# A change to a kernel

A Trainium2 kernel in raw Bass. Each change is traced through the code before it is run; then its result is given, and at the end why.

## The inputs

From the reference program:

~~~python
kernel_name = 'mk_adaln_ffn_d2_seqx_r8_5d6784'
~~~

The reference program's inputs, by name, type and shape:

~~~text
x: float32 [128, 32, 512]
cond_128: float32 [128, 128]
fside_S_0: float32 [32]
L0_cond_W0: float32 [128, 128]
L0_cond_b0: float32 [128]
L0_cond_W1: float32 [128, 128]
L0_cond_b1: float32 [128]
L0_cond_W2: float32 [128, 8]
L0_cond_b2: float32 [8]
L0_cond_weight: float32 [8, 32, 32, 1]
L0_cond_bias_k: float32 [8, 32]
L0_ffn_W_up: float32 [512, 512]
L0_ffn_gate_w: float32 [4, 512]
L0_ffn_expert_bias: float32 [4]
L0_ffn_lora_A: float32 [4, 8, 512]
L0_ffn_lora_B: float32 [4, 512, 8]
L1_cond_weight: float32 [32, 8, 9]
L1_cond_c_weight: float32 [32, 128]
L1_ffn_W_base: float32 [512, 512]
L1_ffn_b_base: float32 [512]
L1_ffn_W_gate: float32 [8, 512]
L1_ffn_A: float32 [8, 16, 512]
L1_ffn_B: float32 [8, 512, 16]
~~~

## The kernel

This version passes the check below. Parts that the changes do not touch are left out, as marked.

~~~python
from contextlib import ExitStack
import concourse.bass as bass
from concourse import mybir
ALU = mybir.AluOpType
ACT = mybir.ActivationFunctionType
AX_X = mybir.AxisListType.X
F32 = mybir.dt.float32
F32R = mybir.dt.float32r
U32 = mybir.dt.uint32
P = 128
B = 128
C = 32
H = 512
SPT = P // C
NT = B // SPT
NQ = 4
NM = H // NQ
KC = H // P
E0, R0 = 4, 8
Z0 = E0 * R0
E1, R1 = 8, 16
KATT = 8
TAPS = 9
GROUPS = 4
GC = C // GROUPS
SLOTS = TAPS + NQ - 1
PAD = NM + 2
HALF = H // 2
L0W = H + Z0 + E0
L1W = HALF + P + E1
XQ = 16 * SPT
EARLY = 4 * P
REST = 3
LOWEST = -3.4028234663852886e38
def adaln_ffn(nc, x, cond, fside, W0, b0, W1, b1, W2, b2, wmix, bias_k, w_up, gate_w,
# ... lines 36 to 38 left out
    rows_dram = nc.dram_tensor("agg_rows", [B * C], F32, kind="Internal").ap()
    with ExitStack() as ctx:
        def sb(name, shape, dt=F32):
            return ctx.enter_context(nc.sbuf_tensor(name, shape, dt))
        def sem(name):
            return ctx.enter_context(nc.semaphore(name))
        def bank(name, banks=1):
            return ctx.enter_context(nc.psum_tensor(name, [P, banks, 512], F32))
        ps_mix, ps_conv, ps_turn, ps_ct = (bank(n) for n in ("ps_mix", "ps_conv", "ps_turn", "ps_ct"))
        ps_up, ps_base = bank("ps_up", 2), bank("ps_base", 2)
# ... lines 49 to 54 left out
        wup_raw, wbase_raw = sb("wup_raw", [P, NQ, H]), sb("wbase_raw", [P, KC, H])
        ga_raw, a1_raw, g1_raw = sb("ga_raw", [Z0 + E0, H]), sb("a1_raw", [P, H]), sb("g1_raw", [E1, H])
        lb_raw, b1m_raw = sb("lb_raw", [P, E0, NQ, R0]), sb("b1m_raw", [P, E1, NQ, R1])
        ident = sb("ident", [P, P])
# ... lines 59 to 70 left out
        biasT = sb("biasT", [P, B])
# ... lines 72 to 74 left out
        up_hi, up_lo = sb("up_hi", [P, KC, L0W], F32R), sb("up_lo", [P, KC, L0W], F32R)
        base_hi = sb("base_hi", [P, NQ, 2, L1W], F32R)
        base_lo = sb("base_lo", [P, NQ, 2, L1W], F32R)
        lb_w, lb_tmp = sb("lb_w", [3 * Z0, H], F32R), sb("lb_tmp", [3 * Z0, H], F32R)
        b1_hi, b1_lo = sb("b1_hi", [P, H], F32R), sb("b1_lo", [P, H], F32R)
        taps = sb("taps", [C, GROUPS, GC, TAPS + 2 * (NQ - 1)])
        taps_q = sb("taps_q", [C, SLOTS, C, NQ])
        conv_hi, conv_lo = sb("conv_hi", [P, SLOTS, C], F32R), sb("conv_lo", [P, SLOTS, C], F32R)
        wmix_rep = sb("wmix_rep", [C, KATT, SPT, C])
# ... lines 84 to 89 left out
        y32, y_hi, y_lo = sb("y32", [P, KC, P]), sb("y_hi", [P, KC, P], F32R), sb("y_lo", [P, KC, P], F32R)
        gl0, m80, ix0 = sb("gl0", [P, 8]), sb("m80", [P, 8]), sb("ix0", [P, 8], U32)
        zm = sb("zm", [P, 3, Z0])
        zT = sb("zT", [3 * Z0, P], F32R)
        x1p = sb("x1p", [P, NQ, NM])
        x1b = sb("x1b", [P, 2, H])
        xq = sb("xq", [P, SPT, PAD])
        xq_hi, xq_lo = sb("xq_hi", [P, SPT, PAD], F32R), sb("xq_lo", [P, SPT, PAD], F32R)
        c32, c_hi, c_lo = sb("c32", [P, SPT, NM]), sb("c_hi", [P, NQ, P], F32R), sb("c_lo", [P, NQ, P], F32R)
# ... lines 99 to 103 left out
        ot = sb("ot", [P, 2, H])
        in_cond, in_mlp = sem("in_cond"), [sem(f"in_mlp{n}") for n in range(3)]
        in_mix, in_bias, in_ctx, in_conv = sem("in_mix"), sem("in_bias"), sem("in_ctx"), sem("in_conv")
        in_rows, in_b1 = sem("in_rows"), sem("in_b1")
        in_up, in_base = [sem("in_up0"), sem("in_up1")], sem("in_base")
        in_small0, in_a1, in_fside, in_gate = sem("in_small0"), sem("in_a1"), sem("in_fside"), sem("in_gate")
        x_in = [sem("x_in0"), sem("x_in1")]
        rows_out, rows_in = sem("rows_out"), [sem("rows_in0"), sem("rows_in_rest")]
        xq_in, stored = sem("xq_in"), [sem("stored0"), sem("stored1")]
# ... lines 113 to 121 left out
        aggb_ready, ctx_ready, attb_ready = sem("aggb_ready"), sem("ctx_ready"), sem("attb_ready")
# ... lines 123 to 125 left out
        wmix_copied, lane_copied, lb_copied, b1_copied = (sem("wmix_copied"), sem("lane_copied"),
                                                          sem("lb_copied"), sem("b1_copied"))
        fill_done, fill_hi, fill_lo = sem("fill_done"), sem("fill_hi"), sem("fill_lo")
        prod_done, gsum_done, mixw_done = sem("prod_done"), sem("gsum_done"), sem("mixw_done")
        mix_done, y32_done, yhi_done, ylo_done = sem("mix_done"), sem("y32_done"), sem("yhi_done"), sem("ylo_done")
        up_done, gate0_step, z_ready, zt_done, zT_ready = (sem("up_done"), sem("gate0_step"), sem("z_ready"),
                                                           sem("zt_done"), sem("zT_ready"))
        upgate_done, basegate_done = sem("upgate_done"), sem("basegate_done")
        lb_done, x1_done, x1b_done = sem("lb_done"), sem("x1_done"), sem("x1b_done")
        xqhi_done, xqlo_done, ct_done = sem("xqhi_done"), sem("xqlo_done"), sem("ct_done")
        conv_done, c32_done, chi_done, clo_done = sem("conv_done"), sem("c32_done"), sem("chi_done"), sem("clo_done")
        base_done, gate1_step, m81_ready, e2_ready, hw_done = (sem("base_done"), sem("gate1_step"), sem("m81_ready"),
                                                               sem("e2_ready"), sem("hw_done"))
        zhi_done, slots_ready = sem("zhi_done"), sem("slots_ready")
        ht_done, hthi_done, htlo_done = sem("ht_done"), sem("hthi_done"), sem("htlo_done")
        delta_done, out_done = sem("delta_done"), sem("out_done")
        fills = []
# ... lines 143 to 148 left out
        LB_FILL = len(fills)
        fills.append(((lb_copied, 1), [lb_rep[:, q].rearrange("m a e r -> m (a e r)")
                                        for q in range(NQ)], NQ, NM, None, None))
        fills.append(((in_gate, 16), [g1_raw[:, q:H:NQ] for q in range(NQ)], NQ, E1,
                      base_hi[:, :, 0, HALF + P:L1W], base_lo[:, :, 0, HALF + P:L1W]))
        for q in range(NQ):
            fills.append(((in_base, 32), [wbase_raw[:, dc, q:H:NQ] for dc in range(KC)], KC, P,
                          base_hi[:, q, :, 0:HALF].rearrange("m j (k d) -> m j k d", k=2),
                          base_lo[:, q, :, 0:HALF].rearrange("m j (k d) -> m j k d", k=2)))
        fills.append(((in_a1, 16), [a1_raw[:, q:H:NQ] for q in range(NQ)], NQ, P,
                      base_hi[:, :, 0, HALF:HALF + P], base_lo[:, :, 0, HALF:HALF + P]))
        fills.append(((b1_copied, 1), [b1m_t[:, q].rearrange("m e r -> m (e r)") for q in range(NQ)], NQ, NM,
                      b1_hi[:].rearrange("p (m q) -> p q m", q=NQ), b1_lo[:].rearrange("p (m q) -> p q m", q=NQ)))
        NF = len(fills)
        NF0 = LB_FILL + 1
        NF1, NF2 = NF0 + 1, NF0 + 1 + NQ
        bank_of = [ps_up[:, 0], ps_up[:, 1], ps_base[:, 0], ps_base[:, 1], ps_ct[:, 0], ps_turn[:, 0],
                   ps_mix[:, 0, SLOTS * C:], ps_base[:, 0], ps_base[:, 1], ps_ct[:, 0], ps_conv[:, 0],
                   ps_base[:, 0], ps_base[:, 1]]
        bank_free = [None, None, None, None, (wmix_ready, 1), None,
                     (y32_done, 1), (fill_lo, 3), (fill_lo, 4), (fill_lo, 5), (ctx_ready, 1),
                     (fill_lo, 8), (fill_lo, 9)]
        assert len(bank_of) == len(bank_free) == NF
        def fill_bank(n, parts=P):
            _, _, cnt, width, hi, _ = fills[n]
            v = bank_of[n][0:parts, 0:cnt * width].rearrange("p (k d) -> p k d", k=cnt)
            if hi is not None and len(hi.shape) == 4:
                v = v.rearrange("p (j k) d -> p j k d", j=2)
            return v
        def once(tile):
            return not isinstance(tile, int) or 0 <= tile < NT
        def after(eng, sem, count):
            if not isinstance(count, int) or count > 0:
                eng.wait_ge(sem, count)
        FIRST, LAST = 4, NT - 2
        STEPS = NT + 2
        def iterate(eng, body):
            for i in range(FIRST):
                body(i, i % 2)
            with eng.Fori(FIRST // 2, LAST // 2) as pair:
                body(pair * 2, 0)
                body(pair * 2 + 1, 1)
            for i in range(LAST, STEPS):
                body(i, i % 2)
        def pair_count(i, par, off):
            return (i + (off - (par + off) % 2)) * 8 + 16
        def position_major(c):
            return c[:].rearrange("m p (b o) -> m b p o", b=SPT)
        block = ctx.enter_context(nc.Block())
        @block.sync
        def _(sp):
            def load_x(t, par):
                sp.dma_start(xt[:, par], x_rows[bass.ds(t * P, P), :]).then_inc(x_in[par], 16)
            def load_base(half):
                k2 = slice(half * KC // 2, (half + 1) * KC // 2)
                sp.dma_start(wbase_raw[:, k2], w_base.rearrange("(k p) h -> p k h", p=P)[:, k2])\
                    .then_inc(in_base, 16)
            sp.dma_start(cond_s[:], cond).then_inc(in_cond, 16)
            sp.dma_start(W0_s[:], W0).then_inc(in_mlp[0], 16)
            sp.dma_start(b0_s[:], b0.rearrange("(p a) -> p a", a=1)).then_inc(in_mlp[0], 16)
            sp.dma_start(W1_s[:], W1).then_inc(in_mlp[1], 16)
            sp.dma_start(b1_s[:], b1.rearrange("(p a) -> p a", a=1)).then_inc(in_mlp[1], 16)
            sp.dma_start(W2_s[:], W2).then_inc(in_mlp[2], 16)
            sp.dma_start(b2_s[:], b2.partition_broadcast(P)).then_inc(in_mlp[2], 16)
            sp.dma_start(biask_s[:], bias_k).then_inc(in_bias, 16)
            sp.dma_start(wmix_s[:], wmix.rearrange("k o i a -> o k (i a)")).then_inc(in_mix, 16)
# ... lines 215 to 235 left out
            def body(i, par):
                if once(i):
                    sp.wait_ge(x1_done, i + 1)
                    after(sp, xqlo_done, i)
                    for b in range(SPT):
                        sp.dma_start(xq[:, b, 1:1 + NM], x1p[b * C:(b + 1) * C]).then_inc(xq_in, 16)
                    if not isinstance(i, int) or i + 2 < NT:
                        load_x(i + 2, par)
                if isinstance(i, int) and i < REST:
                    part = (B * C - EARLY) // REST
                    cols = slice(EARLY + i * part, B * C if i == REST - 1 else EARLY + (i + 1) * part)
                    sp.dma_start(rows[:, cols], rows_dram[cols].partition_broadcast(P)).then_inc(rows_in[1], 16)
                if once(i - 2):
                    sp.wait_ge(out_done, i - 1)
                    sp.dma_start(out_rows[bass.ds((i - 2) * P, P), :], ot[:, par]).then_inc(stored[par], 16)
            iterate(sp, body)
            for par in range(2):
                sp.wait_ge(stored[par], 16 * (NT // 2))
        @block.gpsimd
        def _(pool):
            pool.memset(ident[:], 0.0).then_inc(ident_zero, 1)
            pool.wait_ge(ident_zero, 1)
            pool.affine_select(out=ident[:], in_=ident[:], compare_op=ALU.not_equal, fill=1.0, base=0,
                               pattern=[[-1, P]], channel_multiplier=1).then_inc(ident_ready, 1)
            pool.dma_start(ga_raw[0:Z0], lora_a.rearrange("e r h -> (e r) h")).then_inc(in_small0, 16)
            pool.dma_start(ga_raw[Z0:Z0 + E0], gate_w).then_inc(in_small0, 16)
            pool.dma_start(lb_raw[:].rearrange("m e q r -> m e (q r)"),
# ... lines 263 to 269 left out
            def make_prod(t):
                after(pool, gsum_done, t * 2)
                pool.tensor_tensor(prod[:], wmix_t[:], att_b[:, bass.ds(t, 1), :].to_broadcast([P, C, KATT]),
                                   ALU.mult).then_inc(prod_done, 1)
# ... lines 274 to 280 left out
            make_prod(1)
            pool.dma_start(b1m_raw[:].rearrange("m e q r -> m e (q r)"),
                           bb1.rearrange("e (m q) r -> m e (q r)", q=NQ)).then_inc(in_b1, 16)
            pool.wait_ge(y32_done, 1)
            pool.wait_ge(yhi_done, 1)
            pool.tensor_tensor(y_lo[:], y32[:], y_hi[:], ALU.subtract).then_inc(ylo_done, 1)
            pool.wait_ge(in_b1, 16)
            pool.tensor_copy(b1m_t[:], b1m_raw[:].rearrange("m e q r -> m q e r")).then_inc(b1_copied, 1)
            def body(i, par):
                if once(i - 1):
                    pool.wait_ge(xqhi_done, i)
                    pool.wait_ge(xq_in, i * XQ)
                    pool.tensor_tensor(xq_lo[:], xq[:], xq_hi[:], ALU.subtract).then_inc(xqlo_done, 1)
                if once(i + 2):
                    make_prod(i + 2)
                if once(i + 1):
                    pool.wait_ge(y32_done, i + 2)
                    pool.wait_ge(yhi_done, i + 2)
                    pool.tensor_tensor(y_lo[:], y32[:], y_hi[:], ALU.subtract).then_inc(ylo_done, 1)
                if isinstance(i, int) and i == 0:
                    pool.wait_ge(in_rows, 32)
                if once(i):
                    pool.wait_ge(x1_done, i + 1)
                    after(pool, out_done, i - 1)
                    pool.tensor_tensor(x1b[:, par].rearrange("p (m q) -> p m q", q=NQ),
                                       x1p[:].rearrange("p q m -> p m q"),
                                       bbase_s[:].rearrange("p (m q) -> p m q", q=NQ),
                                       ALU.add).then_inc(x1b_done, 1)
            iterate(pool, body)
        @block.scalar
        def _(act):
            act.wait_ge(ident_ready, 1)
            act.activation(h1T[:, 0:1], ident[:, 0:1], ACT.Gelu).then_inc(table_loaded, 1)
            act.wait_ge(in_mlp[0], 32)
            act.wait_ge(mlp_done, 1)
# ... lines 316 to 320 left out
            act.activation(ex[:, 0:1], ident[:, 0:1], ACT.Exp).then_inc(table_loaded, 1)
            def high_part(n):
                act.wait_ge(fill_done, n + 1)
                if n == LB_FILL:
                    v = fill_bank(n, 3 * Z0)
                    act.activation(lb_w[0:2 * Z0].rearrange("p (k d) -> p k d", k=NQ), v[0:2 * Z0],
                                   ACT.Copy).then_inc(fill_hi, 1)
                    act.activation(lb_tmp[2 * Z0:].rearrange("p (k d) -> p k d", k=NQ), v[2 * Z0:],
                                   ACT.Copy).then_inc(fill_hi, 1)
                else:
                    act.activation(fills[n][4], fill_bank(n), ACT.Copy).then_inc(fill_hi, 1)
            def y_high(t):
                act.wait_ge(y32_done, t + 1)
                act.activation(y_hi[:], y32[:], ACT.Copy).then_inc(yhi_done, 1)
            act.wait_ge(att_step, 3)
            act.wait_ge(table_loaded, 2)
            act.activation(ex[:], lg[:], ACT.Exp, bias=negm[:, 0:1], accum_out=exsum[:, 0:1]).then_inc(exp_done, 1)
            act.wait_ge(taps_ready, 1)
            for q in range(NQ):
# ... lines 340 to 346 left out
            act.wait_ge(conv_turned, 1)
            act.activation(conv_hi[:], ps_mix[:, 0, 0:SLOTS * C].rearrange("p (s o) -> p s o", s=SLOTS),
                           ACT.Copy).then_inc(convhi_ready, 1)
            high_part(NF0)
            def body(i, par):
                if once(i - 2):
                    act.wait_ge(m81_ready, i - 1)
                    act.activation(e2[:], m81[:, 0:1], ACT.Exp, bias=m81[:, 1:2], scale=-1.0).then_inc(e2_ready, 1)
                if once(i - 1):
                    if isinstance(i, int) and i == 1:
                        act.wait_ge(consts_ready, 3)
                    act.wait_ge(xq_in, i * XQ)
                    after(act, conv_done, i - 1)
                    act.activation(xq_hi[:], xq[:], ACT.Copy).then_inc(xqhi_done, 1)
                if once(i - 2):
                    act.wait_ge(ht_done, i - 1)
                    act.activation(hT_hi[:], ps_turn[:, 0, 0:P], ACT.Copy).then_inc(hthi_done, 1)
                if isinstance(i, int) and i == 0:
                    high_part(NF1)
                    high_part(NF1 + 1)
                if once(i):
                    act.wait_ge(zt_done, i + 1)
                    act.activation(zT[:], ps_turn[0:3 * Z0, 0, 0:P], ACT.Copy).then_inc(zhi_done, 1)
                if isinstance(i, int) and i == 0:
                    for n in range(NF1 + 2, NF2):
                        high_part(n)
                if once(i - 1):
                    act.wait_ge(ct_done, i)
                    for half in range(2):
                        q2 = slice(half * NQ // 2, (half + 1) * NQ // 2)
                        act.activation(position_major(c_hi)[:, :, q2],
                                       ps_ct[:, 0].rearrange("m (b p o) -> m b p o", b=SPT, p=NQ)[:, :, q2],
                                       ACT.Copy).then_inc(chi_done, 1)
                if once(i + 1):
                    y_high(i + 1)
                if isinstance(i, int) and i == 0:
                    for n in range(NF2, NF):
                        high_part(n)
            iterate(act, body)
        @block.vector
        def _(dve):
# ... lines 388 to 398 left out
            def low_part(n):
                dve.wait_ge(fill_hi, n + 1 + (n >= LB_FILL))
                if n == LB_FILL:
                    dve.tensor_tensor(lb_w[2 * Z0:].rearrange("p (k d) -> p k d", k=NQ),
                                      fill_bank(n, 3 * Z0)[2 * Z0:],
                                      lb_tmp[2 * Z0:].rearrange("p (k d) -> p k d", k=NQ),
                                      ALU.subtract).then_inc(fill_lo, 1)
                else:
                    dve.tensor_tensor(fills[n][5], fill_bank(n), fills[n][4], ALU.subtract).then_inc(fill_lo, 1)
            def mix_sums(t, half):
                if half == 0:
                    dve.wait_ge(prod_done, t + 1)
                o2 = slice(half * C // 2, (half + 1) * C // 2)
                dve.tensor_reduce(gsum[:, o2], prod[:, o2], AX_X, ALU.add).then_inc(gsum_done, 1)
            def mix_blocks(t, half):
                if half == 0:
                    dve.wait_ge(gsum_done, t * 2 + 2)
                    after(dve, mix_done, t)
                b2 = slice(half * SPT // 2, (half + 1) * SPT // 2)
                dve.tensor_tensor(mix_w[:, b2], gsum[:].unsqueeze(1).to_broadcast([P, SPT // 2, C]),
                                  quad[:, b2].unsqueeze(2).to_broadcast([P, SPT // 2, C]), ALU.mult)\
                    .then_inc(mixw_done, 1)
            def y_sum(t):
                if isinstance(t, int) and t == EARLY // P:
                    dve.wait_ge(rows_in[1], 16 * REST)
                dve.wait_ge(mix_done, t + 1)
                after(dve, ylo_done, t)
                dve.tensor_tensor(y32[:], ps_mix[:, 0].rearrange("p (k r) -> p k r", k=KC),
                                  rows[:, bass.ds(t * P, P)].unsqueeze(1).to_broadcast([P, KC, P]),
                                  ALU.add).then_inc(y32_done, 1)
# ... lines 429 to 474 left out
            dve.wait_ge(wctx_turned, 1)
            dve.tensor_copy(wctxT[:], ps_conv[:, 0, 0:C].unsqueeze(1).to_broadcast([P, NQ, C])).then_inc(wctx_copied, 1)
            low_part(2)
            dve.wait_ge(rows_in[0], 16)
            y_sum(0)
            for n in range(3, NF0):
                low_part(n)
            dve.wait_ge(ctx_done, 1)
            dve.wait_ge(in_fside, 64)
            dve.tensor_scalar(biasT[:], ps_conv[:, 0, 0:B], fside_s[:, 0:1], None, ALU.add).then_inc(ctx_ready, 1)
            dve.wait_ge(convhi_ready, 1)
            dve.wait_ge(fill_hi, NF0 + 2)
            dve.tensor_tensor(conv_lo[:], ps_mix[:, 0, 0:SLOTS * C].rearrange("p (s o) -> p s o", s=SLOTS),
                              conv_hi[:], ALU.subtract).then_inc(conv_ready, 1)
            low_part(NF0)
            dve.wait_ge(in_rows, 32)
            def turned_low(t):
                dve.wait_ge(hthi_done, t + 1)
                dve.tensor_tensor(hT_lo[:], ps_turn[:, 0, 0:P], hT_hi[:], ALU.subtract).then_inc(htlo_done, 1)
            def x1_sum(t, par):
                dve.wait_ge(lb_done, t + 1)
                after(dve, xq_in, t * XQ)
                after(dve, x1b_done, t)
                dve.tensor_tensor(x1p[:].rearrange("p (j q) m -> p j q m", j=2),
                                  ps_up[:, :, 0:HALF].rearrange("p j (q m) -> p j q m", q=2),
                                  xt[:, par].rearrange("p (m j q) -> p j q m", j=2, q=2), ALU.add)\
                    .then_inc(x1_done, 1)
            def z_low(t):
                dve.wait_ge(zhi_done, t + 1)
                dve.tensor_tensor(zT[Z0:2 * Z0], ps_turn[Z0:2 * Z0, 0, 0:P], zT[Z0:2 * Z0], ALU.subtract)\
                    .then_inc(zT_ready, 1)
            G1 = 5
            G0 = 3
            slots = ps_base[:, 0, L1W:L1W + E1]
            def body(i, par):
# ... lines 510 to 559 left out
                if isinstance(i, int) and i == 0:
                    low_part(NF1)
                    low_part(NF1 + 1)
                if once(i):
                    z_low(i)
                final = isinstance(i, int) and i == NT - 1
                if final:
                    x1_sum(i, par)
                if once(i - 1):
                    dve.wait_ge(conv_done, i)
                    after(dve, ct_done, i - 1)
                    for half in range(2):
                        b2 = slice(half * SPT // 2, (half + 1) * SPT // 2)
                        dve.tensor_tensor(c32[:, b2], ps_conv[:, 0].rearrange("p (b m) -> p b m", b=SPT)[:, b2],
                                          biasT[:, bass.ds((i - 1) * SPT + half * (SPT // 2), SPT // 2)].unsqueeze(2)
                                          .to_broadcast([P, SPT // 2, NM]), ALU.add).then_inc(c32_done, 1)
                if once(i - 2):
                    dve.wait_ge(delta_done, i - 1)
                    dve.wait_ge(x1b_done, i - 1)
                    after(dve, stored[par], pair_count(i, par, -4))
                    dve.tensor_tensor(ot[:, par].rearrange("p (j d) -> p j d", j=2), ps_base[:, :, 0:HALF],
                                      x1b[:, par].rearrange("p (j d) -> p j d", j=2), ALU.add)\
                        .then_inc(out_done, 1)
                if once(i) and not final:
                    x1_sum(i, par)
                if once(i - 1):
                    dve.wait_ge(chi_done, i * 2)
                    dve.tensor_tensor(position_major(c_lo),
                                      ps_ct[:, 0].rearrange("m (b p o) -> m b p o", b=SPT, p=NQ),
                                      position_major(c_hi), ALU.subtract).then_inc(clo_done, 1)
                if once(i + 1):
                    y_sum(i + 1)
# ... lines 592 to 599 left out
        def _(pe):
            pe.wait_ge(ident_ready, 1)
            def fill(n):
                load, blocks, cnt, width, _, _ = fills[n]
                pe.wait_ge(*load)
                if bank_free[n]:
                    pe.wait_ge(*bank_free[n])
                for k, src in enumerate(blocks):
                    rows_in_, cols = src.shape[0], width
                    outp = 3 * Z0 if n == LB_FILL else P
                    mm = pe.transpose(bank_of[n][0:outp, k * cols:(k + 1) * cols], src,
                                      ident[0:rows_in_, 0:rows_in_])
                mm.then_inc(fill_done, 1)
# ... lines 613 to 628 left out
            pe.wait_ge(att_step, 5)
            pe.transpose(ps_mix[0:KATT, 0, 0:P], att[:], ident[:]).then_inc(att_turned, 1)
            pe.wait_ge(in_bias, 16)
            pe.wait_ge(attT_copied, 1)
            pe.matmul(ps_mix[:, 0, 0:C], attT[:], biask_s[:], start=True, stop=True).then_inc(aggb_done, 1)
            pe.wait_ge(spread_ready, 1)
            pe.wait_ge(lane_copied, 1)
            pe.matmul(ps_conv[:, 0, 0:NT * KATT], lane_rep[:].rearrange("p j o -> p (j o)"),
                      att_spread[:].rearrange("p t k -> p (t k)"), start=True, stop=True)\
                .then_inc(attb_done, 1)
            def turn_hw(t):
                pe.wait_ge(hw_done, t + 1)
                pe.wait_ge(zT_ready, t + 2 if once(t + 1) else NT)
                pe.transpose(ps_turn[:, 0, 0:P], hw[:].rearrange("p e r -> p (e r)"), ident[:])\
                    .then_inc(ht_done, 1)
            def turn_z(t):
                pe.wait_ge(z_ready, t + 1)
                after(pe, htlo_done, t - 1)
                after(pe, zT_ready, t)
                pe.transpose(ps_turn[0:3 * Z0, 0, 0:P],
                             zm[:].rearrange("p a z -> p (a z)"),
                             ident[:]).then_inc(zt_done, 1)
            def lora_delta(t):
                pe.wait_ge(zT_ready, t + 1)
                for j in range(2):
                    mm = pe.matmul(ps_up[:, j, 0:HALF], zT[:], lb_w[:, j * HALF:(j + 1) * HALF],
                                   start=False, stop=True, skip_group_check=True)
                mm.then_inc(lb_done, 1)
            def mix(t, par):
                pe.wait_ge(x_in[par], pair_of_x(t, par))
                pe.wait_ge(mixw_done, (t + 1) * 2)
                if isinstance(t, int) and t == 1:
                    pe.wait_ge(conv_ready, 1)
                    pe.wait_ge(fill_lo, NF1)
                for k in range(KC):
                    mm = pe.matmul(ps_mix[:, 0, k * P:(k + 1) * P], xt[:, par, k * P:(k + 1) * P],
                                   mix_w[:].rearrange("p b o -> p (b o)"), start=True, stop=True)
                mm.then_inc(mix_done, 1)
            def pair_of_x(t, par):
                return (t - par) * 8 + 16
            fill(0)
            fill(1)
            pe.wait_ge(in_ctx, 16)
            pe.wait_ge(attb_ready, 1)
            pe.transpose(ps_conv[:, 0, 0:C], wctx_s[:], ident[0:C, 0:C]).then_inc(wctx_turned, 1)
            fill(2)
            pe.wait_ge(aggb_ready, 1)
# ... lines 676 to 679 left out
            for n in range(3, NF1):
                fill(n)
            pe.wait_ge(taps_ready, 1 + NQ)
            for s in range(SLOTS):
                mm = pe.transpose(ps_mix[:, 0, s * C:(s + 1) * C],
                                  taps_q[:, SLOTS - 1 - s].rearrange("o c q -> o (c q)"), ident[0:C, 0:C])
            mm.then_inc(conv_turned, 1)
            pe.wait_ge(fill_lo, LB_FILL)
            def body(i, par):
                if once(i):
                    pe.wait_ge(yhi_done, i + 1)
                    after(pe, x1_done, i)
                    for j, cols, done in ((1, slice(HALF, L0W), upgate_done), (0, slice(0, HALF), up_done)):
                        into = ps_up[:, j, 0:cols.stop - cols.start]
                        for k in range(KC):
                            for w in (up_hi, up_lo):
                                pe.matmul(into, y_hi[:, k], w[:, k, cols], start=(k == 0 and w is up_hi),
                                          stop=False, skip_group_check=True)
                        if j == 1:
                            pe.wait_ge(ylo_done, i + 1)
                        for k in range(KC):
                            mm = pe.matmul(into, y_lo[:, k], up_hi[:, k, cols], start=False,
                                           stop=(k == KC - 1), skip_group_check=True)
                        mm.then_inc(done, 1)
                if isinstance(i, int) and i == 0:
                    for n in range(NF1, NF2):
                        fill(n)
                    pe.wait_ge(fill_lo, NF0)
                if isinstance(i, int) and i == 1:
                    pe.wait_ge(consts_ready, 3)
                    pe.wait_ge(fill_lo, NF)
                    pe.wait_ge(slots_ready, 1)
                final = isinstance(i, int) and i == NT - 1
                last = isinstance(i, int) and i >= NT
                if once(i - 2) and not last:
                    turn_hw(i - 2)
                if once(i - 1):
                    pe.wait_ge(xqhi_done, i)
                    after(pe, c32_done, (i - 1) * 2)
                    for part, (rhs, weights) in enumerate(((xq_hi, (conv_hi, conv_lo)), (xq_lo, (conv_hi,)))):
                        if part == 1:
                            if last:
                                turn_hw(i - 2)
                            if final:
                                lora_delta(i)
                            elif once(i):
                                turn_z(i)
                            pe.wait_ge(xqlo_done, i)
                        for w in weights:
                            for d in (-1, 0, 1):
# ... lines 730 to 734 left out
                            if final and part == 0 and w is conv_hi:
                                turn_z(i)
                    mm.then_inc(conv_done, 1)
                elif last:
                    turn_hw(i - 2)
                if once(i) and not once(i - 1):
                    turn_z(i)
                if once(i - 2):
                    pe.wait_ge(hthi_done, i - 1)
                    for n, (lhs, w) in enumerate(((hT_hi, b1_hi), (hT_hi, b1_lo), (hT_lo, b1_hi))):
                        if n == 2:
                            pe.wait_ge(htlo_done, i - 1)
                        for j in range(2):
                            mm = pe.matmul(ps_base[:, j, 0:HALF], lhs[:], w[:, j * HALF:(j + 1) * HALF],
                                           start=False, stop=(n == 2), skip_group_check=True)
                    mm.then_inc(delta_done, 1)
                if once(i) and not final:
                    lora_delta(i)
                if once(i - 1):
                    after(pe, clo_done, i - 1)
                    for b in range(SPT):
                        if b % (SPT // 2) == 0:
                            pe.wait_ge(c32_done, (i - 1) * 2 + 1 + b // (SPT // 2))
                        mm = pe.transpose(ps_ct[:, 0, b * P:(b + 1) * P], c32[:, b], ident[:])
                    mm.then_inc(ct_done, 1)
                if once(i + 1):
                    mix(i + 1, 1 - par)
                if isinstance(i, int) and i == 0:
                    for n in range(NF2, NF):
                        fill(n)
                if once(i - 1):
                    after(pe, out_done, i - 1)
                    for j, width, done in ((0, L1W, basegate_done), (1, HALF, base_done)):
                        for q in range(NQ):
                            if j == 0 and q % (NQ // 2) == 0:
                                pe.wait_ge(chi_done, (i - 1) * 2 + 1 + q // (NQ // 2))
                            for w in (base_hi, base_lo):
                                pe.matmul(ps_base[:, j, 0:width], c_hi[:, q], w[:, q, j, 0:width],
                                          start=(q == 0 and w is base_hi), stop=False, skip_group_check=True)
                        if j == 0:
                            pe.wait_ge(clo_done, i)
                        for q in range(NQ):
                            mm = pe.matmul(ps_base[:, j, 0:width], c_lo[:, q], base_hi[:, q, j, 0:width],
# ... lines 778 to 780 left out
_INS = ['x', 'cond_128', 'fside_S_0', 'L0_cond_W0', 'L0_cond_b0', 'L0_cond_W1', 'L0_cond_b1', 'L0_cond_W2',
# ... lines 782 to 784 left out
def kernel(**inputs):
# ... lines 786 to 791 left out
    for name in _INS:
        a = _np.ascontiguousarray(inputs[name])
        arrays[f"in_{name}"] = a
        args.append(nc.dram_tensor(f"in_{name}", a.shape, _mybir.dt.from_np(a.dtype), kind="ExternalInput").ap())
    out = nc.dram_tensor("out_x", (B, C, H), F32, kind="ExternalOutput")
# ... lines 797 to 799 left out
~~~

## The check

Each version is built for the chip and then run in the instruction-level simulator with its race detector on. The run must end, and the outputs must be finite and agree with the reference within bounds. A version can fail by a data race, a semaphore race, a deadlock, NaN or inf, wrong values, a read of memory that it has not written, or a refusal by the build. The simulator fills memory that was never written with NaN and refuses most reads of bytes that still belong to an earlier tile.

## Change 1, to the kernel above

~~~diff
--- before.py
+++ after.py
@@ -77,6 +77,7 @@
         base_lo = sb("base_lo", [P, NQ, 2, L1W], F32R)
         lb_w, lb_tmp = sb("lb_w", [3 * Z0, H], F32R), sb("lb_tmp", [3 * Z0, H], F32R)
         b1_hi, b1_lo = sb("b1_hi", [P, H], F32R), sb("b1_lo", [P, H], F32R)
+        base_p, a1_p, g1_p = sb("base_p", [P, KC, H]), sb("a1_p", [P, H]), sb("g1_p", [E1, H])
         taps = sb("taps", [C, GROUPS, GC, TAPS + 2 * (NQ - 1)])
         taps_q = sb("taps_q", [C, SLOTS, C, NQ])
         conv_hi, conv_lo = sb("conv_hi", [P, SLOTS, C], F32R), sb("conv_lo", [P, SLOTS, C], F32R)
@@ -126,6 +127,7 @@
         wmix_copied, lane_copied, lb_copied, b1_copied = (sem("wmix_copied"), sem("lane_copied"),
                                                           sem("lb_copied"), sem("b1_copied"))
         fill_done, fill_hi, fill_lo = sem("fill_done"), sem("fill_hi"), sem("fill_lo")
+        basep_ready, a1p_ready, g1p_ready = sem("basep_ready"), sem("a1p_ready"), sem("g1p_ready")
         prod_done, gsum_done, mixw_done = sem("prod_done"), sem("gsum_done"), sem("mixw_done")
         mix_done, y32_done, yhi_done, ylo_done = sem("mix_done"), sem("y32_done"), sem("yhi_done"), sem("ylo_done")
         up_done, gate0_step, z_ready, zt_done, zT_ready = (sem("up_done"), sem("gate0_step"), sem("z_ready"),
@@ -149,25 +151,26 @@
         LB_FILL = len(fills)
         fills.append(((lb_copied, 1), [lb_rep[:, q].rearrange("m a e r -> m (a e r)")
                                         for q in range(NQ)], NQ, NM, None, None))
-        fills.append(((in_gate, 16), [g1_raw[:, q:H:NQ] for q in range(NQ)], NQ, E1,
-                      base_hi[:, :, 0, HALF + P:L1W], base_lo[:, :, 0, HALF + P:L1W]))
-        for q in range(NQ):
-            fills.append(((in_base, 32), [wbase_raw[:, dc, q:H:NQ] for dc in range(KC)], KC, P,
-                          base_hi[:, q, :, 0:HALF].rearrange("m j (k d) -> m j k d", k=2),
-                          base_lo[:, q, :, 0:HALF].rearrange("m j (k d) -> m j k d", k=2)))
-        fills.append(((in_a1, 16), [a1_raw[:, q:H:NQ] for q in range(NQ)], NQ, P,
+        for k in range(KC):
+            cols = slice(k * P, (k + 1) * P)
+            fills.append(((basep_ready, KC), [base_p[:, dc, cols] for dc in range(KC)], KC, P,
+                          base_hi[:, k, :, 0:HALF].rearrange("m j (k d) -> m j k d", k=2),
+                          base_lo[:, k, :, 0:HALF].rearrange("m j (k d) -> m j k d", k=2)))
+        fills.append(((a1p_ready, 1), [a1_p[:, k * P:(k + 1) * P] for k in range(KC)], KC, P,
                       base_hi[:, :, 0, HALF:HALF + P], base_lo[:, :, 0, HALF:HALF + P]))
         fills.append(((b1_copied, 1), [b1m_t[:, q].rearrange("m e r -> m (e r)") for q in range(NQ)], NQ, NM,
                       b1_hi[:].rearrange("p (m q) -> p q m", q=NQ), b1_lo[:].rearrange("p (m q) -> p q m", q=NQ)))
+        fills.append(((g1p_ready, 1), [g1_p[:, k * P:(k + 1) * P] for k in range(KC)], KC, E1,
+                      base_hi[:, :, 0, HALF + P:L1W], base_lo[:, :, 0, HALF + P:L1W]))
         NF = len(fills)
-        NF0 = LB_FILL + 1
-        NF1, NF2 = NF0 + 1, NF0 + 1 + NQ
+        NF1 = LB_FILL + 1
+        NF2 = NF1 + KC
         bank_of = [ps_up[:, 0], ps_up[:, 1], ps_base[:, 0], ps_base[:, 1], ps_ct[:, 0], ps_turn[:, 0],
-                   ps_mix[:, 0, SLOTS * C:], ps_base[:, 0], ps_base[:, 1], ps_ct[:, 0], ps_conv[:, 0],
-                   ps_base[:, 0], ps_base[:, 1]]
+                   ps_base[:, 0], ps_base[:, 1], ps_ct[:, 0], ps_conv[:, 0],
+                   ps_base[:, 0], ps_base[:, 1], ps_ct[:, 0]]
         bank_free = [None, None, None, None, (wmix_ready, 1), None,
-                     (y32_done, 1), (fill_lo, 3), (fill_lo, 4), (fill_lo, 5), (ctx_ready, 1),
-                     (fill_lo, 8), (fill_lo, 9)]
+                     (fill_lo, 3), (fill_lo, 4), (fill_lo, 5), (ctx_ready, 1),
+                     (fill_lo, 7), (fill_lo, 8), (fill_lo, 9)]
         assert len(bank_of) == len(bank_free) == NF
         def fill_bank(n, parts=P):
             _, _, cnt, width, hi, _ = fills[n]
@@ -246,7 +249,7 @@
                     cols = slice(EARLY + i * part, B * C if i == REST - 1 else EARLY + (i + 1) * part)
                     sp.dma_start(rows[:, cols], rows_dram[cols].partition_broadcast(P)).then_inc(rows_in[1], 16)
                 if once(i - 2):
-                    sp.wait_ge(out_done, i - 1)
+                    sp.wait_ge(out_done, (i - 1) * 2)
                     sp.dma_start(out_rows[bass.ds((i - 2) * P, P), :], ot[:, par]).then_inc(stored[par], 16)
             iterate(sp, body)
             for par in range(2):
@@ -281,9 +284,23 @@
             make_prod(1)
             pool.dma_start(b1m_raw[:].rearrange("m e q r -> m e (q r)"),
                            bb1.rearrange("e (m q) r -> m e (q r)", q=NQ)).then_inc(in_b1, 16)
+            def chunk_rows(w):
+                return w.rearrange("d (k m q) -> d k q m", k=KC, q=NQ)
+            def by_chunk(w):
+                return w.rearrange("d (k q m) -> d k q m", k=KC, q=NQ)
+            pool.wait_ge(in_base, 16)
+            for dc in range(KC // 2):
+                pool.tensor_copy(by_chunk(base_p[:, dc]), chunk_rows(wbase_raw[:, dc])).then_inc(basep_ready, 1)
             pool.wait_ge(y32_done, 1)
             pool.wait_ge(yhi_done, 1)
             pool.tensor_tensor(y_lo[:], y32[:], y_hi[:], ALU.subtract).then_inc(ylo_done, 1)
+            pool.wait_ge(in_base, 32)
+            for dc in range(KC // 2, KC):
+                pool.tensor_copy(by_chunk(base_p[:, dc]), chunk_rows(wbase_raw[:, dc])).then_inc(basep_ready, 1)
+            pool.wait_ge(in_a1, 16)
+            pool.tensor_copy(by_chunk(a1_p[:]), chunk_rows(a1_raw[:])).then_inc(a1p_ready, 1)
+            pool.wait_ge(in_gate, 16)
+            pool.tensor_copy(by_chunk(g1_p[:]), chunk_rows(g1_raw[:])).then_inc(g1p_ready, 1)
             pool.wait_ge(in_b1, 16)
             pool.tensor_copy(b1m_t[:], b1m_raw[:].rearrange("m e q r -> m q e r")).then_inc(b1_copied, 1)
             def body(i, par):
@@ -301,7 +318,7 @@
                     pool.wait_ge(in_rows, 32)
                 if once(i):
                     pool.wait_ge(x1_done, i + 1)
-                    after(pool, out_done, i - 1)
+                    after(pool, out_done, (i - 1) * 2)
                     pool.tensor_tensor(x1b[:, par].rearrange("p (m q) -> p m q", q=NQ),
                                        x1p[:].rearrange("p q m -> p m q"),
                                        bbase_s[:].rearrange("p (m q) -> p m q", q=NQ),
@@ -347,7 +364,6 @@
             act.wait_ge(conv_turned, 1)
             act.activation(conv_hi[:], ps_mix[:, 0, 0:SLOTS * C].rearrange("p (s o) -> p s o", s=SLOTS),
                            ACT.Copy).then_inc(convhi_ready, 1)
-            high_part(NF0)
             def body(i, par):
                 if once(i - 2):
                     act.wait_ge(m81_ready, i - 1)
@@ -361,6 +377,12 @@
                 if once(i - 2):
                     act.wait_ge(ht_done, i - 1)
                     act.activation(hT_hi[:], ps_turn[:, 0, 0:P], ACT.Copy).then_inc(hthi_done, 1)
+                if once(i - 1):
+                    act.wait_ge(conv_done, i)
+                    after(act, ct_done, (i - 1) * 2)
+                    for b in range(SPT):
+                        act.activation(c32[:, b], ps_conv[:, 0, b * NM:(b + 1) * NM], ACT.Identity,
+                                       bias=biasT[:, bass.ds((i - 1) * SPT + b, 1)]).then_inc(c32_done, 1)
                 if isinstance(i, int) and i == 0:
                     high_part(NF1)
                     high_part(NF1 + 1)
@@ -371,7 +393,7 @@
                     for n in range(NF1 + 2, NF2):
                         high_part(n)
                 if once(i - 1):
-                    act.wait_ge(ct_done, i)
+                    act.wait_ge(ct_done, i * 2)
                     for half in range(2):
                         q2 = slice(half * NQ // 2, (half + 1) * NQ // 2)
                         act.activation(position_major(c_hi)[:, :, q2],
@@ -477,16 +499,14 @@
             low_part(2)
             dve.wait_ge(rows_in[0], 16)
             y_sum(0)
-            for n in range(3, NF0):
+            for n in range(3, NF1):
                 low_part(n)
             dve.wait_ge(ctx_done, 1)
             dve.wait_ge(in_fside, 64)
             dve.tensor_scalar(biasT[:], ps_conv[:, 0, 0:B], fside_s[:, 0:1], None, ALU.add).then_inc(ctx_ready, 1)
             dve.wait_ge(convhi_ready, 1)
-            dve.wait_ge(fill_hi, NF0 + 2)
             dve.tensor_tensor(conv_lo[:], ps_mix[:, 0, 0:SLOTS * C].rearrange("p (s o) -> p s o", s=SLOTS),
                               conv_hi[:], ALU.subtract).then_inc(conv_ready, 1)
-            low_part(NF0)
             dve.wait_ge(in_rows, 32)
             def turned_low(t):
                 dve.wait_ge(hthi_done, t + 1)
@@ -503,6 +523,20 @@
                 dve.wait_ge(zhi_done, t + 1)
                 dve.tensor_tensor(zT[Z0:2 * Z0], ps_turn[Z0:2 * Z0, 0, 0:P], zT[Z0:2 * Z0], ALU.subtract)\
                     .then_inc(zT_ready, 1)
+            def turn_c(t):
+                after(dve, clo_done, t)
+                for half in range(2):
+                    dve.wait_ge(c32_done, t * SPT + (half + 1) * (SPT // 2))
+                    dve.transpose(ps_ct[:, 0, half * HALF:(half + 1) * HALF],
+                                  c32[:, half * (SPT // 2):(half + 1) * (SPT // 2)].rearrange("p b m -> p (b m)"))\
+                        .then_inc(ct_done, 1)
+            def out_sum(i, par, j):
+                if j == 0:
+                    dve.wait_ge(delta_done, i - 1)
+                    dve.wait_ge(x1b_done, i - 1)
+                    after(dve, stored[par], pair_count(i, par, -4))
+                dve.tensor_tensor(ot[:, par, j * HALF:(j + 1) * HALF], ps_base[:, j, 0:HALF],
+                                  x1b[:, par, j * HALF:(j + 1) * HALF], ALU.add).then_inc(out_done, 1)
             G1 = 5
             G0 = 3
             slots = ps_base[:, 0, L1W:L1W + E1]
@@ -560,28 +594,20 @@
                 if isinstance(i, int) and i == 0:
                     low_part(NF1)
                     low_part(NF1 + 1)
-                if once(i):
-                    z_low(i)
                 final = isinstance(i, int) and i == NT - 1
                 if final:
+                    z_low(i)
                     x1_sum(i, par)
                 if once(i - 1):
-                    dve.wait_ge(conv_done, i)
-                    after(dve, ct_done, i - 1)
-                    for half in range(2):
-                        b2 = slice(half * SPT // 2, (half + 1) * SPT // 2)
-                        dve.tensor_tensor(c32[:, b2], ps_conv[:, 0].rearrange("p (b m) -> p b m", b=SPT)[:, b2],
-                                          biasT[:, bass.ds((i - 1) * SPT + half * (SPT // 2), SPT // 2)].unsqueeze(2)
-                                          .to_broadcast([P, SPT // 2, NM]), ALU.add).then_inc(c32_done, 1)
+                    turn_c(i - 1)
+                if once(i) and not final:
+                    z_low(i)
                 if once(i - 2):
-                    dve.wait_ge(delta_done, i - 1)
-                    dve.wait_ge(x1b_done, i - 1)
-                    after(dve, stored[par], pair_count(i, par, -4))
-                    dve.tensor_tensor(ot[:, par].rearrange("p (j d) -> p j d", j=2), ps_base[:, :, 0:HALF],
-                                      x1b[:, par].rearrange("p (j d) -> p j d", j=2), ALU.add)\
-                        .then_inc(out_done, 1)
+                    out_sum(i, par, 0)
                 if once(i) and not final:
                     x1_sum(i, par)
+                if once(i - 2):
+                    out_sum(i, par, 1)
                 if once(i - 1):
                     dve.wait_ge(chi_done, i * 2)
                     dve.tensor_tensor(position_major(c_lo),
@@ -636,6 +662,20 @@
             pe.matmul(ps_conv[:, 0, 0:NT * KATT], lane_rep[:].rearrange("p j o -> p (j o)"),
                       att_spread[:].rearrange("p t k -> p (t k)"), start=True, stop=True)\
                 .then_inc(attb_done, 1)
+            def up_half(t, j, cols, done, between=None):
+                into = ps_up[:, j, 0:cols.stop - cols.start]
+                for k in range(KC):
+                    for w in (up_hi, up_lo):
+                        pe.matmul(into, y_hi[:, k], w[:, k, cols], start=(k == 0 and w is up_hi),
+                                  stop=False, skip_group_check=True)
+                if j == 1:
+                    pe.wait_ge(ylo_done, t + 1)
+                if between is not None:
+                    between(t)
+                for k in range(KC):
+                    mm = pe.matmul(into, y_lo[:, k], up_hi[:, k, cols], start=False,
+                                   stop=(k == KC - 1), skip_group_check=True)
+                mm.then_inc(done, 1)
             def turn_hw(t):
                 pe.wait_ge(hw_done, t + 1)
                 pe.wait_ge(zT_ready, t + 2 if once(t + 1) else NT)
@@ -659,7 +699,6 @@
                 pe.wait_ge(mixw_done, (t + 1) * 2)
                 if isinstance(t, int) and t == 1:
                     pe.wait_ge(conv_ready, 1)
-                    pe.wait_ge(fill_lo, NF1)
                 for k in range(KC):
                     mm = pe.matmul(ps_mix[:, 0, k * P:(k + 1) * P], xt[:, par, k * P:(k + 1) * P],
                                    mix_w[:].rearrange("p b o -> p (b o)"), start=True, stop=True)
@@ -686,44 +725,33 @@
             mm.then_inc(conv_turned, 1)
             pe.wait_ge(fill_lo, LB_FILL)
             def body(i, par):
+                final = isinstance(i, int) and i == NT - 1
+                last = isinstance(i, int) and i >= NT
                 if once(i):
                     pe.wait_ge(yhi_done, i + 1)
                     after(pe, x1_done, i)
-                    for j, cols, done in ((1, slice(HALF, L0W), upgate_done), (0, slice(0, HALF), up_done)):
-                        into = ps_up[:, j, 0:cols.stop - cols.start]
-                        for k in range(KC):
-                            for w in (up_hi, up_lo):
-                                pe.matmul(into, y_hi[:, k], w[:, k, cols], start=(k == 0 and w is up_hi),
-                                          stop=False, skip_group_check=True)
-                        if j == 1:
-                            pe.wait_ge(ylo_done, i + 1)
-                        for k in range(KC):
-                            mm = pe.matmul(into, y_lo[:, k], up_hi[:, k, cols], start=False,
-                                           stop=(k == KC - 1), skip_group_check=True)
-                        mm.then_inc(done, 1)
+                    up_half(i, 1, slice(HALF, L0W), upgate_done)
+                if once(i) and (final or not once(i - 1)):
+                    up_half(i, 0, slice(0, HALF), up_done)
                 if isinstance(i, int) and i == 0:
                     for n in range(NF1, NF2):
                         fill(n)
-                    pe.wait_ge(fill_lo, NF0)
+                    pe.wait_ge(fill_lo, NF1)
                 if isinstance(i, int) and i == 1:
                     pe.wait_ge(consts_ready, 3)
                     pe.wait_ge(fill_lo, NF)
                     pe.wait_ge(slots_ready, 1)
-                final = isinstance(i, int) and i == NT - 1
-                last = isinstance(i, int) and i >= NT
-                if once(i - 2) and not last:
+                if once(i - 2) and final:
                     turn_hw(i - 2)
                 if once(i - 1):
                     pe.wait_ge(xqhi_done, i)
-                    after(pe, c32_done, (i - 1) * 2)
+                    after(pe, c32_done, (i - 1) * SPT)
                     for part, (rhs, weights) in enumerate(((xq_hi, (conv_hi, conv_lo)), (xq_lo, (conv_hi,)))):
                         if part == 1:
-                            if last:
+                            if once(i - 2) and not final:
                                 turn_hw(i - 2)
                             if final:
                                 lora_delta(i)
-                            elif once(i):
-                                turn_z(i)
                             pe.wait_ge(xqlo_done, i)
                         for w in weights:
                             for d in (-1, 0, 1):
@@ -739,6 +767,8 @@
                     turn_hw(i - 2)
                 if once(i) and not once(i - 1):
                     turn_z(i)
+                elif once(i) and not final:
+                    up_half(i, 0, slice(0, HALF), up_done, turn_z)
                 if once(i - 2):
                     pe.wait_ge(hthi_done, i - 1)
                     for n, (lhs, w) in enumerate(((hT_hi, b1_hi), (hT_hi, b1_lo), (hT_lo, b1_hi))):
@@ -750,21 +780,14 @@
                     mm.then_inc(delta_done, 1)
                 if once(i) and not final:
                     lora_delta(i)
-                if once(i - 1):
-                    after(pe, clo_done, i - 1)
-                    for b in range(SPT):
-                        if b % (SPT // 2) == 0:
-                            pe.wait_ge(c32_done, (i - 1) * 2 + 1 + b // (SPT // 2))
-                        mm = pe.transpose(ps_ct[:, 0, b * P:(b + 1) * P], c32[:, b], ident[:])
-                    mm.then_inc(ct_done, 1)
                 if once(i + 1):
                     mix(i + 1, 1 - par)
                 if isinstance(i, int) and i == 0:
                     for n in range(NF2, NF):
                         fill(n)
                 if once(i - 1):
-                    after(pe, out_done, i - 1)
                     for j, width, done in ((0, L1W, basegate_done), (1, HALF, base_done)):
+                        after(pe, out_done, (i - 2) * 2 + 1 + j)
                         for q in range(NQ):
                             if j == 0 and q % (NQ // 2) == 0:
                                 pe.wait_ge(chi_done, (i - 1) * 2 + 1 + q // (NQ // 2))
~~~

### Trace

1. The diff, in order.
- Adds SBUF `base_p`, `a1_p`, `g1_p` and semaphores `basep_ready`, `a1p_ready`, `g1p_ready`.
- Reorders fills: gate fill moves last, `NF0` goes, `NF1 = LB_FILL + 1`, new `bank_of`/`bank_free`.
- sync and gpsimd: `out_done` counts two per tile; gpsimd gains permuting copies, including a wait on `in_base` at 16.
- scalar: loses `high_part(NF0)`, gains the `c32` bias step; `ct_done` now counts two per tile.
- vector: loses the `c32` add, gains `turn_c` into `ps_ct` and `out_sum` by halves; `z_low` moves.
- tensor: `up_half` split out, `turn_z`/`turn_hw` moved, `ps_ct` transposes removed, `out_done` waits per half.

2. Fill table. The old length 13 equals LB_FILL + 8, so LB_FILL = 5. Now NF1 = 6, NF2 = 10, and NF = 6 + 4 + 1 + 1 + 1 = 13, which the assert accepts. Reuse: fill 6 takes `ps_base[:, 0]` after fill 2 (`fill_lo` 3), 7 after 3 (4), 8 takes `ps_ct` after 4 (5), 9 takes `ps_conv` after `ctx_ready`, 10 after 6 (7), 11 after 7 (8), 12 after 8 (9). `low_part(n)` leaves `fill_lo` at n+1, so each threshold names the right reader.

3. Does the new weight order match a transpose on the vector engine? The Trainium skill's VectorE page says that transpose works on independent 32×32 blocks. Partition q*32+o, column b*128+k*32+m of `c32` therefore lands on partition q*32+m, column b*128+k*32+o. `chunk_rows` reads h as (k m q) and `by_chunk` stores (k q m), so chunk k, row q*32+m of a fill holds h = k*128+m*4+q. The contraction agrees. `a1_p` and `g1_p` use the same mapping. Output is fp32 into PSUM, a 4-byte write, which the PSUM page allows VectorE.

4. Is `pool.wait_ge(in_base, 16)` safe? `load_base` increments `in_base` by 16 for both halves, and the earlier readers waited for 32. With both transfers in flight, 16 can be a mixture of their partial increments; the DMA page warns of exactly this. The calls of `load_base` lie in left-out lines, so whether the second half is issued only after the first has landed is not visible. This stays a possible fault, not an established one.

5. `out_done`. At step i, `out_sum` leaves 2(i-2)+1+j for half j. PE before overwriting half j with tile i-1 waits for (i-2)*2+1+j: at i=2 that is 1 and 2, tile 0's two reads. At i=1 the values are -1 and 0, skipped by `after`. Sync waits (i-1)*2, which is 2 for tile 0. Gpsimd before writing `x1b[:, par]` at i waits (i-1)*2, the end of tile i-2. These counts hold.

6. `c32` and `ct_done`. At step 1 scalar waits `conv_done` 1, writes four blocks, `c32_done` becomes 4. `turn_c(0)` waits 2 then 4 and raises `ct_done` to 2; scalar then waits `ct_done` 2 before making `c_hi`. At step 2 scalar waits `ct_done` 2 before rewriting `c32`, and PE waits `c32_done` 4 before rewriting `ps_conv`. `turn_c(1)` waits `clo_done` 1 before overwriting `ps_ct`. Data ordering is closed.

7. A middle trip, i=10. PE: `up_half` j=1, convolution of tile 9 with `turn_hw(8)` in part 1, `conv_done` 10, then `up_half` j=0 with `turn_z(10)` between, the delta, `lora_delta(10)`. Scalar: `xq_hi`, `hT_hi` on `ht_done` 9, `c32` on `conv_done` 10, `zT` on `zt_done` 11. Vector: `turn_c(9)`, `z_low(10)`, `out_sum` 0, `x1_sum`. PE has raised `conv_done` before it needs any `zT_ready` of tile 10, so scalar's order is met. No cycle appears among the printed lines.

8. The last full trip, i = NT-1 = 31 (B=128, SPT=4, NT=32). LAST is 30, so this trip is unrolled with an int and `final` is true. PE now takes the other path: after the `conv_hi` weights in part 0 it runs `turn_z(i)`, and at the start of part 1 runs
`if final: lora_delta(i)`, whose first line is `pe.wait_ge(zT_ready, t + 1)`, value 32. The increment `mm.then_inc(conv_done, 1)` comes only after both parts.

9. Who raises `zT_ready` to 32? Only `z_low(31)`, which opens with `dve.wait_ge(zhi_done, t + 1)`, value 32. `zhi_done` is raised once per tile by scalar's `act.activation(zT[:], ...)`. Is anything in front of it in scalar's body at i=31? Yes, the inserted block:
`act.wait_ge(conv_done, i)`, value 31. Earlier trips i=1..30 gave 30 increments, so the 31st is the one PE makes at i=31, after part 1.

10. The chain closes: PE at `zT_ready` 32 needs vector's `z_low(31)`; vector needs scalar's `zhi_done` 32; scalar is stopped at `conv_done` 31; that needs PE past `lora_delta(31)`. Could another line release it? Scalar's body has no `final` branch, and its printed order is `hT_hi`, `c32`, then `zT`. Before the change, scalar's copy of `zT` preceded everything depending on tile 30's convolution, and vector ran `z_low` before waiting `conv_done`. Vector still hoists `z_low` for `final`; scalar does not. The engines' instruction streams run in program order, so no schedule avoids it.

11. Remaining places. At i=0 PE waits `basep_ready` 4 in `fill(6)`; gpsimd needs loads, `y32_done` 1 and `yhi_done` 1 before its copies, none depending on that fill. At i=32 scalar's `once(i)` is false, and PE runs `turn_hw` without `lora_delta`, so no second cycle forms there.

12. Weighing. The `in_base` wait at 16 could show as a semaphore race, but depends on unseen issue lines. The cycle at trip 31 is certain on every schedule from printed lines. The forecast is that the run stops with tensor, scalar and vector waiting on each other in the final trip.

Verdict before the run: it deadlocks (chance of passing: 4 in 100).

### Result

The version failed with a semaphore race.

~~~text
SemaphoreRace: Pool (I-226) waits for semaphore $112 in_base >= 16, which can be met by SP (I-65) (incremented it to 16) and also by SP (I-68) (incremented it to 32): on hardware the wait may pass after either.
~~~

## Trying a fix

Step 4 found it: the transfers SP (I-65) and SP (I-68) both count on `in_base`, so Pool's (I-226) wait for 16 names neither half. Each half needs its own semaphore, keeping the early copies early. Steps 9 and 10's cycle, hidden behind this, is mended too.

~~~diff
--- before.py
+++ after.py
@@ -107,5 +107,5 @@
         in_mix, in_bias, in_ctx, in_conv = sem("in_mix"), sem("in_bias"), sem("in_ctx"), sem("in_conv")
         in_rows, in_b1 = sem("in_rows"), sem("in_b1")
-        in_up, in_base = [sem("in_up0"), sem("in_up1")], sem("in_base")
+        in_up, in_base = [sem("in_up0"), sem("in_up1")], [sem("in_base0"), sem("in_base1")]
         in_small0, in_a1, in_fside, in_gate = sem("in_small0"), sem("in_a1"), sem("in_fside"), sem("in_gate")
         x_in = [sem("x_in0"), sem("x_in1")]
@@ -206,5 +206,5 @@
                 k2 = slice(half * KC // 2, (half + 1) * KC // 2)
                 sp.dma_start(wbase_raw[:, k2], w_base.rearrange("(k p) h -> p k h", p=P)[:, k2])\
-                    .then_inc(in_base, 16)
+                    .then_inc(in_base[half], 16)
             sp.dma_start(cond_s[:], cond).then_inc(in_cond, 16)
             sp.dma_start(W0_s[:], W0).then_inc(in_mlp[0], 16)
@@ -289,5 +289,5 @@
             def by_chunk(w):
                 return w.rearrange("d (k q m) -> d k q m", k=KC, q=NQ)
-            pool.wait_ge(in_base, 16)
+            pool.wait_ge(in_base[0], 16)
             for dc in range(KC // 2):
                 pool.tensor_copy(by_chunk(base_p[:, dc]), chunk_rows(wbase_raw[:, dc])).then_inc(basep_ready, 1)
@@ -295,5 +295,5 @@
             pool.wait_ge(yhi_done, 1)
             pool.tensor_tensor(y_lo[:], y32[:], y_hi[:], ALU.subtract).then_inc(ylo_done, 1)
-            pool.wait_ge(in_base, 32)
+            pool.wait_ge(in_base[1], 16)
             for dc in range(KC // 2, KC):
                 pool.tensor_copy(by_chunk(base_p[:, dc]), chunk_rows(wbase_raw[:, dc])).then_inc(basep_ready, 1)
@@ -378,4 +378,8 @@
                     act.wait_ge(ht_done, i - 1)
                     act.activation(hT_hi[:], ps_turn[:, 0, 0:P], ACT.Copy).then_inc(hthi_done, 1)
+                final = isinstance(i, int) and i == NT - 1
+                if final:
+                    act.wait_ge(zt_done, i + 1)
+                    act.activation(zT[:], ps_turn[0:3 * Z0, 0, 0:P], ACT.Copy).then_inc(zhi_done, 1)
                 if once(i - 1):
                     act.wait_ge(conv_done, i)
@@ -387,5 +391,5 @@
                     high_part(NF1)
                     high_part(NF1 + 1)
-                if once(i):
+                if once(i) and not final:
                     act.wait_ge(zt_done, i + 1)
                     act.activation(zT[:], ps_turn[0:3 * Z0, 0, 0:P], ACT.Copy).then_inc(zhi_done, 1)
~~~

Each half now has one 16-count increment and one wait, so neither wait can be met by the other transfer. In trip 31 scalar copies `zT` before waiting for `conv_done` 31; `turn_z(31)` precedes that increment, so `z_low(31)` can release `lora_delta(31)`. Each tile still raises `zhi_done` once. The risks are a left-out use of `in_base`, likely absent, and a race that the first message hid. A pass is likelier than not. Chance of passing: 80 in 100.

The patched version failed with a data race.

~~~text
PsumBankConflict: PSUM bank conflict (core 0): DVE READ(ps_mix) and the earlier PE WRITE(ps_mix) both use PSUM bank 0, partitions 0-31, and nothing orders them: the earlier instruction is PE instruction #51 and engine DVE is only synchronized with PE instructions through #32. Two engines may not access one 2048-byte PSUM bank within the same 32-partition quadrant at the same time, reads included and whether or not their bytes overlap (here partitions 0-127 on PE and 0-127 on DVE): the bank is one single-ported RAM per partition and the hardware does not arbitrate. On trn2 the NEFF runs to completion and NRT reports TRAINIUM_NC_ERROR_TYPE_PSUM_COLLISION (NRT_EXEC_COMPLETED_WITH_ERR, code 1004), a colliding read can return corrupted data and a colliding Activation or DVE write is mostly dropped; measured for every pairing of a PE write, an Activation read or write and a DVE read or write in one block, clean across quadrants and across banks. Order the two with a semaphore wait, or put them on different banks. (neuron-cc's scheduler fences such pairs, in a pass concourse does not run; T
~~~

### A second try, on top of the first

Neither the `in_base` race nor a deadlock is reported, so an ordering gap they hid now shows. The message, cut at its end, has a DVE read of `ps_mix` unordered against earlier PE write #51; DVE knows PE only through #32. The pair is likely `y_sum(0)`, which waits for `mix_done` 1, against the `conv_turned` transposes that follow. Before the change `range(3, NF1)` ended with the gate fill, in `ps_mix`, whose `bank_free` entry `(y32_done, 1)` held the tensor queue. Moving that fill last removed the wait; `taps_ready` and the fills left there do not name `y_sum(0)`. A repair can supply `y32_done` 1 ahead of the transposes. After the fills is best, since they use other banks. Elsewhere, `mix(1)` waits for `conv_ready`, and the new `bank_free` entries name their readers.

~~~diff
--- before.py
+++ after.py
@@ -723,4 +723,5 @@
             for n in range(3, NF1):
                 fill(n)
+            pe.wait_ge(y32_done, 1)
             pe.wait_ge(taps_ready, 1 + NQ)
             for s in range(SLOTS):
~~~

`y_sum(0)` raises `y32_done` to 1 only after reading `ps_mix`, so the transposes cannot meet it. It needs `mix_done` 1, `rows_in[0]` and low parts through fill 2, none of which depends on the later tensor work, and the tensor queue held this same wait here before the change, so no cycle is added. The remaining risk is a further race in the moved steps or in left-out lines; the printed bank handovers all close. Chance of passing: 83 in 100.

The patched version passed the check.

The run confirms that the patches pass together; the patched version was not run on a chip. The `y32_done` wait cures the bank conflict and gives up only running the transposes beside `y_sum(0)`. "so an ordering gap they hid now shows" credits too much: the cycle lies in trip 31, after this conflict, and could not hide it. The early `zT` copy was not tested alone. That `load_base` runs once per half rests on left-out lines.

## Why change 1 failed

A wait for part of a semaphore's total shows which transfer has landed only if nothing else that may be in flight can fill that count. The rule comes from the message, and the Trainium skill's DMA page gives its ground: a DMA's engines each add their own +1. Before the change the fills waited for `(in_base, 32)`, the total of both transfers, which no partial mix can reach.

The second run gives another rule: accesses of two engines to one PSUM bank within the same 32-partition quadrant must be ordered, so here the transposes must come after the vector engine's read. The gate fill's `(y32_done, 1)` gave that order to the later transposes too.

A run on a chip could go wrong, since the Pool copy could read `wbase_raw` bytes that have not landed; the DMA page reports stale reads on trn2 from such sharing. No run on a chip was made. The simulator reported no stale value, only the ambiguous wait.

The trace in hindsight. Step 4 found the place and then let it go: "This stays a possible fault, not an established one." It left the matter to unseen issue lines. The printed code shows two increments of 16 on one semaphore and a new wait at half the total. Nothing printed makes the second load wait for the first; one such wait in the left-out lines would have closed it, so a strong suspicion was available, and step 12 ranked it too low.

The cycle of steps 8 to 10 holds on the printed lines, but no run reported it: the first stopped on the semaphore race, and the later versions no longer contained it. The first patch removes it by copying `zT` ahead of the `conv_done` wait when `final` is true, and the run of the last version, which keeps that copy, ended.

Step 2 checked bank reuse through `bank_free` alone. It did not visit the removed `ps_mix` fill, whose wait stood before the `conv_turned` transposes. The second run reported a conflict in that bank, and the version with the wait put back passed.

To carry over. When a change adds a wait for part of a semaphore's total, check whether two DMAs that may be in flight together increment it; if they do, wait for the total through all of them, give each transfer its own semaphore, or make the later load wait for the first. When a fill is removed or moved, check which later access relied on its wait.
